# A change to a kernel

A Trainium2 kernel in Tile. Each change is traced through the code before it is run; then its result is given, and at the end why.

## The inputs

The reference program's inputs, by name, type and shape:

~~~text
x: float32 [1024, 512]
src: int32 [16384]
dst: int32 [16384]
L0_gnn_W: float32 [512, 512]
L0_gnn_b: float32 [512]
L0_gnn_diffusion_weights: float32 [4]
L0_ffn_router_w: float32 [64, 512]
L0_ffn_bias: float32 [64]
L0_ffn_shared_w_gate: float32 [2, 256, 512]
L0_ffn_shared_w_up: float32 [2, 256, 512]
L0_ffn_shared_w_down: float32 [2, 512, 256]
L0_ffn_w_gate: float32 [64, 256, 512]
L0_ffn_w_up: float32 [64, 256, 512]
L0_ffn_w_down: float32 [64, 512, 256]
L1_gnn_wc: float32 [512, 512]
L1_gnn_wn: float32 [512, 512]
L1_gnn_bias: float32 [512]
L1_ffn_gate_w: float32 [8, 512]
L1_ffn_w1: float32 [8, 256, 512]
L1_ffn_w2: float32 [8, 512, 256]
L1_ffn_w3: float32 [8, 256, 512]
L1_ffn_sw1: float32 [256, 512]
L1_ffn_sw2: float32 [512, 256]
~~~

## The kernel

This version passes the check below. Parts that the changes do not touch are left out, as marked.

~~~python
import math
from contextlib import ExitStack
import numpy as np
import concourse.bass as bass
import concourse.tile as tile
from concourse import mybir
from concourse.masks import make_identity
F32 = mybir.dt.float32
F16 = mybir.dt.float16
I32 = mybir.dt.int32
U32 = mybir.dt.uint32
AF = mybir.ActivationFunctionType
# ... lines 13 to 16 left out
P = 128
NTOK = 1024
D = 512
NT = 8
NE = 64
F = 256
CAP = 192
# ... lines 24 to 28 left out
XS = 16.0
WS = 64.0
PS = XS * WS
# ... lines 32 to 36 left out
class Kern:
    def __init__(self, tc, A, es, dbg=None):
        self.tc, self.nc, self.A, self.es, self.dbg = tc, tc.nc, A, es, dbg or {}
# ... lines 40 to 45 left out
    def setup(self):
        nc = self.nc
        self.cp = cp = self.pool("consts")
        self.sp = self.pool("small", bufs=4)
        pp = self.pool("psum", space=PSUM)
        self.bk = []
# ... lines 52 to 65 left out
        self.mhalf = cp.tile([P, 1], F32, name="mhalf")
        nc.vector.memset(self.mhalf, -0.5)
    def ln_stats(self, x):
        nc, sp = self.nc, self.sp
# ... lines 70 to 75 left out
        rs = sp.tile([P, 1], F32, name="ln_rs")
        nc.gpsimd.tensor_tensor(rs, ve, self.mhalf, ALU.pow)
        nb = sp.tile([P, 1], F32, name="ln_nb")
        nc.vector.scalar_tensor_tensor(nb, mv[:, 0:1], -1.0, rs, ALU.mult, ALU.mult)
        return rs, nb
    def ln_norm(self, out, x):
        rs, nb = self.ln_stats(x)
# ... lines 83 to 92 left out
    def split_w(self, wh, wl, w):
        nc = self.nc
        nc.scalar.activation(wh, w, AF.Copy, scale=WS)
        nc.vector.scalar_tensor_tensor(wl, w, WS, wh, ALU.mult, ALU.subtract)
# ... lines 97 to 115 left out
    def edges(self, gp, C):
        nc, A, tc = self.nc, self.A, self.tc
# ... lines 118 to 156 left out
        for g in range(NB // GB):
# ... lines 158 to 164 left out
            for b in range(g * GB, g * GB + GB, 2):
                bank = self.bk[2 + (b // 2) % 3]
# ... lines 167 to 196 left out
    def adjacency(self, gp, C, CT, B, rinv):
        nc, sp = self.nc, self.sp
        for j in range(NT):
            js = slice(j * P, (j + 1) * P)
# ... lines 201 to 205 left out
            for h in range(2):
                bank = self.bk[2 + (2 * j + h) % 4]
# ... lines 208 to 212 left out
    def edges_general(self, gp, C, flag):
# ... lines 214 to 216 left out
        with tc.If(nc.values_load(flag[0:1, 0:1], min_val=0, max_val=NEDGE) > 0):
            cd = self.dp.tile([P, NT, NTOK], F16, name="cd")
            src, dst = self.e0[:, :, 0], self.e0[:, :, 1]
# ... lines 220 to 252 left out
    def gnn0(self, xc, prefetch, x1_done):
        nc, A, tc = self.nc, self.A, self.tc
        with ExitStack() as left:
            ga = left.enter_context(tc.tile_pool(name="g0a", bufs=1))
            ch, cl = [ga.tile([P, NT, D], F16, name="ch0")], [ga.tile([P, NT, D], F16, name="cl0")]
            acc = ga.tile([P, NT, D], F32, name="acc")
            rs = ga.tile([P, NT, 2], F32, name="rs")
# ... lines 260 to 263 left out
            with tc.tile_pool(name="cnt", bufs=1, side="right") as cp:
                C = cp.tile([P, NT, NTOK], F16, name="C")
                with tc.tile_pool(name="edge", bufs=1, side="right") as ep:
                    self.flag = self.edges(ep, C)
                    W = ep.tile([P, 4, D], F32, name="W")
# ... lines 269 to 273 left out
                    for i in range(NT):
# ... lines 275 to 278 left out
                        bank = self.bk[6 + i % 2]
# ... lines 280 to 300 left out
            def step(k, i):
                a, b = k % 2, (k + 1) % 2
                ts = slice(i * P, (i + 1) * P)
                bank = self.bk[i % (4 if k < 2 else 3)]
                for j in range(NT):
                    nc.tensor.matmul(bank, B[:, j, ts], ch[a][:, j], start=(j == 0), stop=False)
                    nc.tensor.matmul(bank, B[:, j, ts], cl[a][:, j], start=False, stop=(j == NT - 1))
                if k < 2:
                    nc.scalar.activation(ch[b][:, i], bank, AF.Copy, scale=rinv[:, i:i + 1])
                    nc.vector.scalar_tensor_tensor(cl[b][:, i], bank, rinv[:, i:i + 1], ch[b][:, i],
                                                   ALU.mult, ALU.subtract)
                nc.vector.scalar_tensor_tensor(acc[:, i], bank, wr[:, k, i:i + 1], acc[:, i], ALU.mult, ALU.add)
                if k == 2:
                    nc.vector.scalar_tensor_tensor(xc[:, i], acc[:, i], 0.0, xc[:, i], ALU.max, ALU.add)
            with tc.tile_pool(name="g0c", bufs=1) as gc:
                ch.append(gc.tile([P, NT, D], F16, name="ch1"))
                cl.append(gc.tile([P, NT, D], F16, name="cl1"))
                for k in range(2):
                    for i in range(NT):
                        step(k, i)
            rp = self.rp.enter_context(tc.tile_pool(name="route", bufs=1, side="right"))
            for i in range(NT):
                step(2, i)
                x1_done(rp, i)
    def moe_persist(self, mp):
        self.nE = mp.tile([1, NE], I32, name="nE")
        self.idg = mp.tile([P, 2, NE], I32, name="idg")
        self.ids = mp.tile([P, 2, NE], I32, name="ids")
        self.G = mp.tile([P, 2, NE], F32, name="G")
        self.moe_consts(mp)
    def moe_setup(self, mp):
        nc, A = self.nc, self.A
        self.xs = self.dp.tile([NTOK, 2 * D], F16, name="xs")
        rw = mp.tile([P, 4, NE], F32, name="rw")
        nc.scalar.dma_start(rw, A["router"].rearrange("(c p) n -> p c n", p=P))
        self.rwh = mp.tile([P, 4, NE], F16, name="rwh")
        self.rwl = mp.tile([P, 4, NE], F16, name="rwl")
        self.split_w(self.rwh, self.rwl, rw)
        self.rb = self.bias_row(mp, "rb", A["rbias"])
        self.ioE = mp.tile([P, NE, TOPK], F16, name="ioE")
        nc.gpsimd.iota(self.ioE, pattern=[[1, NE], [0, TOPK]], base=0, channel_multiplier=0,
                       allow_small_or_imprecise_dtypes=True)
        self.ioC = mp.tile([P, CAP, TOPK], F16, name="ioC")
        nc.gpsimd.iota(self.ioC, pattern=[[1, CAP], [0, TOPK]], base=0, channel_multiplier=0,
                       allow_small_or_imprecise_dtypes=True)
        self.eq = mp.tile([P, NT, NE, TOPK], F16, name="eq")
    def moe_consts(self, mp):
        nc = self.nc
        self.tri = mp.tile([P, P], F16, name="tri")
        nc.gpsimd.memset(self.tri, 0.0)
        nc.gpsimd.affine_select(self.tri, self.tri, pattern=[[-1, P]], compare_op=ALU.is_ge, fill=1.0,
                                base=0, channel_multiplier=1)
        self.tid = mp.tile([P, NT], F32, name="tid")
        nc.gpsimd.iota(self.tid, pattern=[[P, NT]], base=1, channel_multiplier=1,
                       allow_small_or_imprecise_dtypes=True)
# ... lines 356 to 362 stand in the diff
        mv = sp.tile([P, 2], F32, name="ln_mv")
        nc.vector.bn_aggr(mv, st)
        ve = sp.tile([P, 1], F32, name="ln_ve")
        nc.vector.tensor_scalar(ve, mv[:, 1:2], 1e-5, 1.0 / (XS * XS), ALU.add, ALU.mult)
        rs = sp.tile([P, 1], F32, name="ln_rs")
# ... lines 368 to 373 stand in the diff
    def route(self, rp, x, i):
        nc, sp = self.nc, self.sp
        ts = slice(i * P, (i + 1) * P)
        xr = rp.tile([P, 2 * D], F16, name="xr", bufs=2)
        scr = rp.tile([P, D], F32, name="scr", bufs=2)
        self.ln_rows(x, xr, scr)
        nc.sync.dma_start(self.xs[ts, :], xr)
        tb = self.bk[4].bitcast(F16)
        for q in range(8):
            nc.tensor.transpose(tb[:, q * P:(q + 1) * P], xr[:, q * P:(q + 1) * P], self.id16)
        nc.scalar.activation(self.xT[:, :, ts], tb.rearrange("p (q n) -> p q n", q=8), AF.Copy)
        bank = self.bk[3 + 2 * (i % 2)]
        lg = bank[:, 0:NE]
# ... lines 387 to 392 left out
        nc.vector.tensor_scalar(nm, m8[:, 0:1], -1.0 / PS, None, ALU.mult)
        ex = sp.tile([P, NE], F32, name="ex", bufs=2)
        zs = sp.tile([P, 1], F32, name="zs")
        nc.scalar.activation(ex, lg, AF.Exp, bias=nm, scale=1.0 / PS, accum_out=zs)
# ... lines 397 to 403 left out
        nc.vector.tensor_tensor(eq, self.ioE, bc(idf.unsqueeze(1), [P, NE, TOPK]), ALU.is_equal)
        pre = bank[:, NE:2 * NE]
        for t in range(i + 1):
            for k in range(TOPK):
                nc.tensor.matmul(pre, self.tri if t == i else self.ones, self.eq[:, t, :, k],
# ... lines 409 to 413 left out
        nc.vector.tensor_scalar(p6, e8[:, :TOPK], rz, 1e-9, ALU.mult, ALU.add, accum_out=ps)
# ... lines 415 to 421 left out
        nc.vector.tensor_tensor(gl, g6, gh, ALU.subtract)
        R = rp.tile([P, 3, NE, TOPK], F16, name="R", bufs=2)
        nc.vector.tensor_scalar(R[:, 0], eq, self.tid[:, i:i + 1], None, ALU.mult)
        nc.gpsimd.tensor_tensor(R[:, 1], eq, bc(gh.unsqueeze(1), [P, NE, TOPK]), ALU.mult)
        nc.gpsimd.tensor_tensor(R[:, 2], eq, bc(gl.unsqueeze(1), [P, NE, TOPK]), ALU.mult)
        t0 = rp.tile([P, NE, TOPK], F16, name="t0", bufs=2)
# ... lines 428 to 434 left out
        for k in range(TOPK):
# ... lines 436 to 439 left out
            nc.tensor.matmul(self.bk[7][:CAP - P, :3 * NE].rearrange("p (r e) -> p r e", r=3), OS[:, P:, k], rr,
# ... lines 441 to 443 left out
    def lists(self, rp):
        nc = self.nc
        cn = self.bk[5][:, 2 * NE:3 * NE]
        for t in range(NT):
            for k in range(TOPK):
                nc.tensor.matmul(cn, self.ones, self.eq[:, t, :, k], start=(t == 0 and k == 0),
                                 stop=(t == NT - 1 and k == TOPK - 1))
        nc.vector.tensor_copy(self.nE, cn[0:1, :])
        for h in range(2):
            n = P if h == 0 else CAP - P
            b = self.bk[6 + h][:n, :]
            nc.vector.tensor_scalar(self.idg[:n, h], b[:, :NE], 1.0, 0.0, ALU.subtract, ALU.max)
            z = rp.tile([P, NE], F32, name="z", bufs=2)
            nc.vector.tensor_scalar(z[:n], b[:, :NE], 0.0, self.dump[:n, h:h + 1], ALU.is_equal, ALU.mult)
            nc.vector.scalar_tensor_tensor(self.ids[:n, h], z[:n], -1.0, b[:, :NE], ALU.add, ALU.add)
            g = rp.tile([P, NE], F32, name="g", bufs=2)
            nc.scalar.activation(g[:n], b[:, NE:2 * NE], AF.Copy)
            nc.vector.tensor_tensor(g[:n], g[:n], b[:, 2 * NE:3 * NE], ALU.add)
            nc.vector.tensor_scalar(self.G[:n, h], g[:n], 1.0 / (1024.0 * PS), None, ALU.mult)
    def acc_init(self, pool):
        nc = self.nc
        self.acc = [self.dp.tile([NTOK + CAP, D], F32, name=f"acc{k}") for k in range(2)]
        zero = pool.tile([P, 2 * D], F32, name="wf0", bufs=WF[0])[:, :D]
        nc.vector.memset(zero, 0.0)
        for a in self.acc:
            for i in range(NT):
                nc.sync.dma_start(a[i * P:(i + 1) * P, :], zero)
            nc.sync.dma_start(a[NTOK:NTOK + P, :], zero)
            nc.sync.dma_start(a[NTOK + P:NTOK + CAP, :], zero[:CAP - P])
    def shared_early(self, ep, xc, todo):
        nc = self.nc
        for q, (s, i) in enumerate(todo):
            bank, y = self.bk[q % 2], self.bk[2]
            x = [self.xT[:, c, i * P:(i + 1) * P] for c in range(8)]
            for k in range(2):
                o = bank[:, k * 2 * P:(k + 1) * 2 * P]
                self.gu_mm([o[:, :P], o[:, P:]], self.W[(0, NE + s), k], x, P)
            sg = ep.tile([P, 2 * P], F32, name="sge")
            nc.scalar.activation(sg, bank[:, :2 * P], AF.Silu, scale=1.0 / PS)
            h32 = ep.tile([P, 2 * P], F32, name="h32e")
            nc.vector.scalar_tensor_tensor(h32, bank[:, 2 * P:], XS / PS, sg, ALU.mult, ALU.mult)
            hh = ep.tile([P, 2 * P], F16, name="hhe")
            nc.vector.tensor_copy(hh, h32)
            hl = ep.tile([P, 2 * P], F16, name="hle")
            nc.gpsimd.tensor_tensor(hl, h32, hh, ALU.subtract)
            v = lambda t: [t[:, f * P:f * P + P] for f in range(2)]
            self.down_mm(y, v(hh), v(hl), self.W[(0, NE + s), 2])
            nc.vector.scalar_tensor_tensor(xc[:, i], y, 0.5 / PS, xc[:, i], ALU.mult, ALU.add)
    def wstart(self):
# ... lines 493 to 499 stand in the diff
                    self.wload(k)
    def wload(self, k):
        if not self.queue[k] or (self.hold and self.queue[k][0][0] in (1, "sw")):
            self.held.append(k)
            return
        a, e = key = self.queue[k].pop(0)
        if a in (0, 1):
            src = self.A[f"w{a}e"][e, :, k * 1024:k * 1024 + 1024]
        else:
            src = self.A[a][:, e * 1024:e * 1024 + 1024]
        wf = self.wp.tile([P, 1024], F32, name=f"wf{k}", bufs=WF[k])
# ... lines 511 to 520 stand in the diff
                self.wconv((0, NE + s), k, [pool.tile([P, 1024], F16, name=f"s{h}{s}{k}") for h in "hl"])
    def wcn_conv(self, q):
        d = [self.sh.tile([P, 1024], F16, name=f"s{h}0{q}") for h in "hl"]
        self.wconv(("wcn", q), q % 2, d)
    def wresume(self):
        held, self.hold, self.held = self.held, False, []
        for k in held:
            self.wload(k)
    def gu_mm(self, outs, w, xts, n):
        wh, wl = w
        for f in range(2):
            for c in range(4):
                s = slice(c * F + f * P, c * F + f * P + P)
                self.mm3(outs[f], wh[:, s], wl[:, s], xts[c], xts[4 + c], c == 0, c == 3)
    def down_mm(self, y, hh, hl, w):
        wh, wl = w
        for f in range(2):
            d = slice(f * D, f * D + D)
            self.nc.tensor.matmul(y, hh[f], wh[:, d], start=f == 0, stop=False)
            self.nc.tensor.matmul(y, hh[f], wl[:, d], start=False, stop=False)
            self.nc.tensor.matmul(y, hl[f], wh[:, d], start=False, stop=f == 1)
    def gather_tiles(self, pool):
        self.GL, self.xas, self.xbs = 4, [], []
        for n, l, m in ((P, self.xas, self.GL), (CAP - P, self.xbs, self.GL - 1)):
            for k in range(m):
                t = pool.tile([n, 2 * D], F16, name=f"x{n}_{k}", bufs=1)
                self.nc.vector.memset(t, 0.0)
                l.append(t)
    def moe(self, ep, xc, units, L):
        nc, tc = self.nc, self.tc
        final = "out" in L
        NU = len(units)
        order = [e for kind, e in units if kind == "e"]
        nxt = {e: order[k + 1] if k + 1 < len(order) else None for k, e in enumerate(order)}
        xas, xbs, GL = self.xas, self.xbs, self.GL
        W, lay = self.W, L["layer"]
        XG, XR, XT, SG, H, Y = {}, {}, {}, {}, {}, {}
# ... lines 558 to 561 left out
        def expert(fn):
            def f(u, *a):
                kind, e = unit(u)
                if kind == "e":
                    fn(u, e, *a)
            return f
        def anyunit(fn):
            def f(u, *a):
                kind, e = unit(u)
                if kind:
                    fn(u, kind, e, *a)
# ... lines 573 to 576 left out
        def pieces(u):
# ... lines 578 to 587 left out
            while not todo and extra and len(out) < 3:
                key, k = extra[0]
# ... lines 590 to 597 left out
            NV[u] = nc.tensor.value_load(L["nE"][0:1, e:e + 1], min_val=0, max_val=NTOK)
        @expert
        def countp(u, e):
            NP[u] = nc.gpsimd.value_load(L["nE"][0:1, e:e + 1], min_val=0, max_val=NTOK)
# ... lines 602 to 613 left out
        ROWS = self.dbg.get("rows", ((32, 64, 96, P), (32, 64)))
        COLS = self.dbg.get("cols", (64, 96, P, 160, CAP))
        def rows(v, fa, fc):
# ... lines 617 to 620 left out
        def gather(u, e):
            k, j = order.index(e) % GL, order.index(e) % (GL - 1)
            def one(t, h, n):
                self.T(("gath", u), nc.gpsimd.indirect_dma_start(
                    out=t[:n], out_offset=None, in_=L["xs"],
                    in_offset=bass.IndirectOffsetOnAxis(ap=L["idg"][:n, h, e:e + 1], axis=0)))
            rows(NP[u], lambda n: one(xas[k], 0, n), lambda n: one(xbs[j], 1, n))
            XG[u] = (xas[k], xbs[j])
        @expert
        def gatherx(u, e):
            if not final:
                return
            k = order.index(e) % 2
            def one(t, h, n):
                nc.gpsimd.indirect_dma_start(
                    out=t[:n], out_offset=None, in_=L["base"],
                    in_offset=bass.IndirectOffsetOnAxis(ap=L["idg"][:n, h, e:e + 1], axis=0))
            rows(NP[u], lambda n: one(xras[k], 0, n), lambda n: one(xrbs[k], 1, n))
            XR[u] = (xras[k], xrbs[k])
# ... lines 640 to 654 left out
        def evacC(u, e):
            t = XT[u][:, :, P:]
            v = tb[:, :512].rearrange("p (q n) -> p q n", q=8)
            with tc.If(NA[u] > P) as c:
                nc.scalar.activation(t, v, AF.Copy)
            with c.Else():
                nc.scalar.activation(t[:, :, :1], v[:, :, :1], AF.Copy)
        @anyunit
        def gate_up(u, kind, e):
            banks = self.bk[2 * (u % 2):2 * (u % 2) + 2]
# ... lines 665 to 671 stand in the diff
            def body(n):
                for b, w in zip(banks, ws):
                    self.gu_mm([b[:, f * m:f * m + n] for f in range(2)], w, [t[:, :n] for t in x], n)
            if kind == "s":
                body(P)
                return
            tiers(NV[u], COLS, body)
        @anyunit
        def silu(u, kind, e):
            bg = self.bk[2 * (u % 2)]
            n = 2 * CAP if kind == "e" else 2 * P
            sg = ep.tile([P, 2 * CAP], F32, name="sg")
            fn = AF.Gelu if final and kind == "s" else AF.Silu
            self.T(("silu", u), nc.scalar.activation(sg[:, :n], bg[:, :n], fn, scale=1.0 / PS))
            SG[u] = sg
        @anyunit
        def hprod(u, kind, e):
            bu = self.bk[2 * (u % 2) + 1]
            n = 2 * CAP if kind == "e" else 2 * P
            if final and kind == "s":
                sg = SG.pop(u)
                hh = ep.tile([P, 2 * CAP], F16, name="hh", bufs=3)
                nc.vector.tensor_scalar(hh[:, :n], sg[:, :n], XS, None, ALU.mult)
                hl = ep.tile([P, 2 * CAP], F16, name="hl", bufs=3)
                nc.vector.scalar_tensor_tensor(hl[:, :n], sg[:, :n], XS, hh[:, :n], ALU.mult, ALU.subtract)
                H[u] = (hh, hl)
                return
            h32 = ep.tile([P, 2 * CAP], F32, name="h32")
            self.T(("h32", u), nc.vector.scalar_tensor_tensor(h32[:, :n], bu[:, :n], XS / PS, SG.pop(u)[:, :n],
                                                              ALU.mult, ALU.mult))
            hh = ep.tile([P, 2 * CAP], F16, name="hh", bufs=3)
# ... lines 703 to 705 left out
        def hlow(u, kind, e):
            if final and kind == "s":
                return
            h32, hh = H[u]
            n = 2 * CAP if kind == "e" else 2 * P
            hl = ep.tile([P, 2 * CAP], F16, name="hl", bufs=3)
            eng = nc.gpsimd if kind == "e" else nc.vector
            self.T(("hl", u), eng.tensor_tensor(hl[:, :n], h32[:, :n], hh[:, :n], ALU.subtract))
            H[u] = (hh, hl)
        @anyunit
# ... lines 716 to 722 stand in the diff
        def downC(u, e):
            hh, hl = H.pop(u)
            w = W.pop(((lay, e), 2))
            y = self.bk[5][:CAP - P]
            v = lambda t: [t[:, f * CAP + P:f * CAP + CAP] for f in range(2)]
            with tc.If(NV[u] > P) as c:
                self.down_mm(y, v(hh), v(hl), w)
# ... lines 730 to 733 left out
        def yout(u, kind, e):
            if kind == "s":
                i = e[1]
                sc = 1.0 if final else 0.5
                nc.vector.scalar_tensor_tensor(xc[:, i], self.bk[4], sc / PS, xc[:, i], ALU.mult, ALU.add)
                if final:
                    nc.sync.dma_start(L["base"][i * P:(i + 1) * P, :], xc[:, i])
                return
            ys = ep.tile([P, D], F32, name="ys0", bufs=3)
            if final:
                nc.vector.scalar_tensor_tensor(ys, self.bk[4], 1.0 / PS, XR[u][0], ALU.mult, ALU.add)
            else:
                self.T(("ys", u), nc.scalar.activation(ys, self.bk[4], AF.Copy, scale=L["G"][:, 0, e:e + 1]))
            Y[u] = ys
# ... lines 748 to 754 stand in the diff
                nc.scalar.activation(ys[:, :1], self.bk[5][:CAP - P, :1], AF.Copy, scale=g)
            Y[u] = (Y[u], ys)
        @expert
        def scatter(u, e):
            k = order.index(e)
# ... lines 760 to 774 stand in the diff
        if final:
            for k in range(2):
                for n, l in ((P, xras), (CAP - P, xrbs)):
                    t = ep.tile([n, D], F32, name=f"r{n}_{k}", bufs=1)
                    nc.gpsimd.memset(t, 0.0)
                    l.append(t)
# ... lines 781 to 788 stand in the diff
        counta(0)
        counta(1)
        trans(0)
        transC(0)
        evac(0)
        evacC(0)
        count(1)
        for u in range(NU + 3):
            count(u + 2)
            counta(u + 2)
            trans(u + 1)
            down(u - 2)
# ... lines 801 to 811 stand in the diff
                    silu(u)
                if e[0] == "wcn":
                    self.wcn_conv(e[1])
                else:
                    self.wconv(e, q)
            if len(todo_now) < 3:
# ... lines 818 to 825 stand in the diff
    def counts(self, gp):
        nc = self.nc
        cps = self.bk[5]
        for i in range(NT):
            for j in range(NT):
                nc.tensor.matmul(cps[:, i:i + 1], self.CT[:, j, i * P:(i + 1) * P], self.ones[:, 0:1],
                                 start=(j == 0), stop=(j == NT - 1))
        ct = gp.tile([P, NT], F32, name="ct")
        nc.vector.tensor_tensor(ct, cps[:, :NT], self.cres, ALU.add)
        nc.vector.reciprocal(self.cinv, ct)
        nc.vector.tensor_scalar(self.cinv, self.cinv, 1.0 / CS, None, ALU.mult)
    def gnn1_init(self, sc):
        self.sc = sc
        self.b1 = sc.tile([P, D], F32, name="b1")
        self.nc.sync.dma_start(self.b1, self.A["b1"].partition_broadcast(P))
        self.g1 = {}
    def g1_load(self, i):
# ... lines 843 to 845 left out
        self.g1["a", i] = t
    def g1_x(self, xc, i):
        nc = self.nc
        x, t = xc[:, i], self.g1.pop(("a", i))
        (nc.vector if i < 2 else nc.gpsimd).tensor_tensor(x, x, t[:, :D], ALU.add)
        nc.vector.tensor_tensor(x, x, t[:, D:], ALU.add)
        xn = self.sc.tile([P, D], F32, name="scr", bufs=2)
        self.ln_norm(xn, x)
        self.g1["n", i] = xn
    def g1_t(self, i):
        xn, bank = self.g1.pop(("n", i)), self.bk[6 + i % 2]
        for c in range(4):
            self.nc.tensor.transpose(bank[:, c * P:(c + 1) * P], xn[:, c * P:(c + 1) * P], self.id32)
    def g1_split(self, i):
        nc = self.nc
        v = self.bk[6 + i % 2].rearrange("p (c n) -> p c n", c=4)
        xh, xl = [self.sc.tile([P, 4, P], F16, name=f"xT{h}1", bufs=2) for h in "hl"]
        nc.scalar.activation(xh, v, AF.Copy, scale=XS)
        nc.vector.scalar_tensor_tensor(xl, v, XS, xh, ALU.mult, ALU.subtract)
        self.g1["x", i] = xh, xl
    def g1_mm(self, xc, i):
        xh, xl = self.g1.pop(("x", i))
        for o, q in zip(self.bk[2 * (i % 2):], (0, 2)):
            for c in range(4):
                wh, wl = [w[:, c % 2 * D:c % 2 * D + D] for w in self.W[("wcn", q + c // 2), c // 2]]
                self.mm3(o, xh[:, c], xl[:, c], wh, wl, c == 0, c == 3)
        self.nc.gpsimd.tensor_tensor(xc[:, i], xc[:, i], self.b1, ALU.add)
    def g1_out(self, xc, i):
        nc = self.nc
        if i % 2 == 0:
            n = [f"s{h}1{i // 2}" if i < 6 else f"b{h}" for h in "hl"]
            p = self.sh if i < 6 else self.sc
            self.g1["b", i // 2] = [p.tile([P, 2 * D], F16, name=m) for m in n]
        al, be = self.bk[2 * (i % 2)], self.bk[2 * (i % 2) + 1]
        bh, bl = self.beta(i)
        nc.vector.scalar_tensor_tensor(xc[:, i], al, 1.0 / PS, xc[:, i], ALU.mult, ALU.add)
        nc.scalar.activation(bh, be, AF.Copy, scale=CS / PS)
        nc.vector.scalar_tensor_tensor(bl, be, CS / PS, bh, ALU.mult, ALU.subtract)
    def beta(self, j):
# ... lines 885 to 890 stand in the diff
        if ok(s + 1):
            self.g1_t(s + 1)
        if ok(s):
            self.g1_mm(xc, s)
        if ok(s - 1):
            self.g1_out(xc, s - 1)
        if ok(s + 1):
            self.g1_split(s + 1)
        if ok(s + 2):
# ... lines 900 to 914 stand in the diff
        with tc.If(nc.values_load(self.flag[0:1, 0:1], min_val=0, max_val=NEDGE) > 0):
            for i in range(NT):
                r = gp.tile([P, NTOK], F16, name="xr", bufs=2)
                nc.sync.dma_start(r, self.resid[:, i])
                tb = self.bk[7].bitcast(F16)
                for j in range(NT):
                    nc.tensor.transpose(tb[:, j * P:(j + 1) * P], r[:, j * P:(j + 1) * P], self.id16)
                rT = gp.tile([P, NTOK], F16, name="xr", bufs=2)
                nc.vector.tensor_copy(rT, tb)
                bank = self.bk[6]
                for j in range(NT):
                    for q, b in enumerate(self.beta(j)):
                        nc.tensor.matmul(bank, rT[:, j * P:(j + 1) * P], b, start=j + q == 0, stop=j + q == NT)
                nc.vector.scalar_tensor_tensor(xc[:, i], bank, self.cinv[:, i:i + 1], xc[:, i], ALU.mult, ALU.add)
    def ffn1_setup(self, mp):
        nc, A = self.nc, self.A
        self.xs1 = self.dp.tile([NTOK, 2 * D], F16, name="xs1")
        self.base1 = self.dp.tile([NTOK, D], F32, name="base1")
        rw = mp.tile([P, 4, 8], F32, name="rw1")
        nc.sync.dma_start(rw, A["router1"].rearrange("(c p) n -> p c n", p=P))
        self.rw1 = (mp.tile([P, 4, 8], F16, name="rw1h"), mp.tile([P, 4, 8], F16, name="rw1l"))
        self.split_w(*self.rw1, rw)
        self.eq1 = mp.tile([P, NT, 8], F16, name="eq1")
        self.sl1 = mp.tile([P, NT], F32, name="sl1")
        self.R1 = mp.tile([P, NT, 8], F16, name="R1")
        self.nE1 = mp.tile([P, 8], I32, name="nE1")
# ... lines 941 to 950 stand in the diff
        nc, xr, tb = self.nc, self.g1.pop(("r", i)), self.bk[4].bitcast(F16)
        for q in range(8):
            nc.tensor.transpose(tb[:, q * P:(q + 1) * P], xr[:, q * P:(q + 1) * P], self.id16)
        nc.scalar.activation(self.xT[:, :, i * P:(i + 1) * P], tb.rearrange("p (q n) -> p q n", q=8), AF.Copy)
    def r1_logits(self, i):
        nc, sp = self.nc, self.sp
# ... lines 957 to 963 left out
        nc.vector.max(m8, ls)
        i8 = sp.tile([P, 8], U32, name="i8")
        nc.vector.max_index(i8, m8, ls)
        idf = sp.tile([P, 1], F32, name="idf1")
        nc.vector.tensor_copy(idf, i8[:, 0:1])
        nc.vector.tensor_scalar(self.eq1[:, i], self.iota[:, :8], idf, None, ALU.is_equal)
# ... lines 970 to 976 stand in the diff
        nc.vector.scalar_tensor_tensor(t0, pre, 1.0, self.eq1[:, i], ALU.mult, ALU.mult,
                                       accum_out=self.sl1[:, i:i + 1])
        OS = self.sc.tile([P, CAP], F16, name="OS1", bufs=2)
# ... lines 980 to 986 stand in the diff
            mx = sp.tile([P, 1], F32, name="mx1")
            nc.vector.tensor_reduce(mx, cn, AX.X, ALU.max)
            nc.vector.tensor_copy(self.most1, mx)
    def r1_lists(self, i):
        nc, OS = self.nc, self.g1.pop(("s", i))
        nc.tensor.matmul(self.bk[6][:, :8], OS[:, :P], self.R1[:, i], start=i == 0, stop=i == NT - 1)
        nc.tensor.matmul(self.bk[7][:CAP - P, :8], OS[:, P:], self.R1[:, i], start=i == 0, stop=i == NT - 1)
        if i == NT - 1:
            for h, b in enumerate((self.bk[6][:, :8], self.bk[7][:CAP - P, :8])):
# ... lines 996 to 1009 stand in the diff
        z = sp.tile([P, 8], F32, name="z1")
        nc.vector.tensor_scalar(z[:n], b, 0.0, self.dump[:n, h:h + 1], ALU.is_equal, ALU.mult)
# ... lines 1012 to 1025 stand in the diff
        v = nc.values_load(self.most1[0:1, 0:1], min_val=0, max_val=NTOK)
        with tc.If(v > CAP):
            lo = rp.tile([P, 1], F32, name="lo1")
            nc.vector.memset(lo, float(CAP))
            with tc.For_i(0, 7, 1) as _:
                for i in range(NT):
                    s = sp.tile([P, 1], F32, name="sr")
                    nc.vector.tensor_tensor(s, self.sl1[:, i:i + 1], lo, ALU.subtract)
# ... lines 1034 to 1036 left out
                idg = rp.tile([P, 8], I32, name="idgr")
                ids = rp.tile([P, 8], I32, name="idsr")
                self.list1(idg, ids, self.bk[6][:, :8], 0)
                for e in range(8):
                    w = []
                    for k in range(3):
                        wf = rp.tile([P, 1024], F32, name="wfr")
                        nc.sync.dma_start(wf, L["w"][e, :, k * 1024:k * 1024 + 1024])
                        wh = rp.tile([P, 1024], F16, name=f"whr{k}")
                        wl = rp.tile([P, 1024], F16, name=f"wlr{k}")
                        self.split_w(wh, wl, wf)
                        w.append((wh, wl))
                    xg = rp.tile([P, 2 * D], F16, name="xgr")
                    xb = rp.tile([P, D], F32, name="xbr")
                    for t, src in ((xg, L["xs"]), (xb, L["base"])):
                        nc.gpsimd.indirect_dma_start(out=t, out_offset=None, in_=src,
                                                     in_offset=bass.IndirectOffsetOnAxis(ap=idg[:, e:e + 1], axis=0))
# ... lines 1054 to 1061 left out
                    nc.scalar.activation(sg, self.bk[0][:, :2 * P], AF.Silu, scale=1.0 / PS)
                    h32 = rp.tile([P, 2 * P], F32, name="h32r")
                    nc.vector.scalar_tensor_tensor(h32, self.bk[1][:, :2 * P], XS / PS, sg, ALU.mult, ALU.mult)
                    hh = rp.tile([P, 2 * P], F16, name="hhr")
                    hl = rp.tile([P, 2 * P], F16, name="hlr")
                    nc.vector.tensor_copy(hh, h32)
                    nc.vector.tensor_tensor(hl, h32, hh, ALU.subtract)
                    v2 = lambda t: [t[:, f * P:f * P + P] for f in range(2)]
                    self.down_mm(self.bk[2], v2(hh), v2(hl), w[2])
                    ys = rp.tile([P, D], F32, name="ysr")
                    nc.vector.scalar_tensor_tensor(ys, self.bk[2], 1.0 / PS, xb, ALU.mult, ALU.add)
                    nc.gpsimd.indirect_dma_start(
                        out=L["out"], out_offset=bass.IndirectOffsetOnAxis(ap=ids[:, e:e + 1], axis=0), in_=ys,
                        in_offset=None, bounds_check=NTOK - 1, oob_is_err=False)
                nc.vector.tensor_scalar(lo, lo, float(P), None, ALU.add)
def build(tc, A, dbg=None):
    nc = tc.nc
    with ExitStack() as es:
        K = Kern(tc, A, es, dbg)
        K.setup()
        K.dp = K.pool("dram", space=DRAM)
        main = K.pool("main")
        xc = main.tile([P, NT, D], F32, name="xc")
        for i in range(NT):
            nc.scalar.dma_start(xc[:, i], A["x"][i * P:(i + 1) * P, :])
        K.cres = main.tile([P, NT], F32, name="cres")
        nc.vector.memset(K.cres, 0.0)
        K.cinv = main.tile([P, NT], F32, name="cinv")
# ... lines 1090 to 1092 left out
        K.ctd = K.dp.tile([P, NT, NTOK], F16, name="ctd")
        shx = es.enter_context(ExitStack())
        K.rp = es.enter_context(ExitStack())
        def prefetch():
# ... lines 1097 to 1099 left out
            K.sh = shx.enter_context(tc.tile_pool(name="sh", bufs=1, side="right"))
            K.xT = K.sh.tile([P, 8, NTOK], F16, name="xT")
            K.shared_conv(K.sh)
            K.moe_setup(K.rp.enter_context(tc.tile_pool(name="rc", bufs=1, side="right")))
        K.gnn0(xc, prefetch, lambda rp, i: K.route(rp, xc[:, i], i))
        K.wq = K.pool("wq")
        L0 = dict(layer=0, nE=K.nE, idg=K.idg, ids=K.ids, G=K.G, xs=K.xs)
        for e, k in ((0, 0), (0, 1), (1, 0), (1, 1), (0, 2)):
            K.wconv((0, e), k)
        n0, n1, n2 = K.dbg.get("ns", (8, 4, 4))
        todo = [(0, i) for i in range(NT)] + [(1, i) for i in range(NT)]
        gx = es.enter_context(ExitStack())
        K.gather_tiles(gx.enter_context(tc.tile_pool(name="gx", bufs=1)))
        with tc.tile_pool(name="se", bufs=2) as se:
            K.shared_early(se, xc, todo[:n0])
# ... lines 1115 to 1118 left out
        for e in range(NE):
            units.append(("e", e))
            if mid and e % (56 // n1) == 56 // n1 - 1:
                units.append(("s", mid.pop(0)))
        units += [("s", q) for q in todo[n0 + n1:]]
        es.enter_context(tc.manual_schedule())
        L0["extra"] = [(("wcn", q), q % 2) for q in range(4)]
        off = len(units) + K.dbg.get("off", 1)
        L0["tail"] = lambda u: K.g1_step(xc, u - off) if u - off >= -2 else None
        with tc.tile_pool(name="ep", bufs=2) as ep:
            K.moe(ep, xc, units, L0)
# ... lines 1130 to 1136 stand in the diff
                K.wresume()
# ... lines 1138 to 1150 stand in the diff
        with tc.tile_pool(name="rest", bufs=1) as rp:
            K.ffn1_rest(rp)
def host(inputs):
    g = {k: np.asarray(v) for k, v in inputs.items()}
    a = {}
    a["x"] = g["x"]
    a["edges"] = np.concatenate([np.stack([g["src"], g["dst"]], 1).astype(np.int32, copy=False),
# ... lines 1158 to 1162 left out
    a["rbias"] = g["L0_ffn_bias"].reshape(1, NE)
# ... lines 1164 to 1166 left out
    lay = lambda w: w.transpose(0, 2, 1).reshape(w.shape[0], -1, P, w.shape[1]).transpose(0, 2, 1, 3).reshape(
        w.shape[0], P, -1)
    a["w0e"] = np.concatenate([lay(wg), lay(wu), lay(wd)], 2)
    a["wcn"] = np.concatenate([lay(g[k].T[None])[0] for k in ("L1_gnn_wc", "L1_gnn_wn")], 1)
    a["b1"] = g["L1_gnn_bias"].reshape(D)
    a["router1"] = np.ascontiguousarray(g["L1_ffn_gate_w"].T)
    a["w1e"] = np.concatenate([lay(g["L1_ffn_w1"]), lay(g["L1_ffn_w3"]), lay(g["L1_ffn_w2"])], 2)
    a["sw"] = np.concatenate([lay(g["L1_ffn_sw1"][None])[0], lay(g["L1_ffn_sw2"][None])[0]], 1)
    return a
def kernel(**inputs):
# ... lines 1177 to 1179 left out
    arrays, A = {}, {}
    for name, a in host(inputs).items():
        arrays[f"in_{name}_dram"] = a
        A[name] = nc.dram_tensor(f"in_{name}_dram", a.shape, mybir.dt.from_np(a.dtype), kind="ExternalInput").ap()
    A["o"] = nc.dram_tensor("out_0_dram", (NTOK, D), F32, kind="ExternalOutput").ap()
    with tile.TileContext(nc, schedule_with_timeline_sim=True) as tc:
        build(tc, A)
    r = run_bass_kernel_spmd(nc, [arrays], core_ids=[0])
    return r.results[0]["out_0_dram"]
~~~

## The check

Each version is built for the chip and then run in the instruction-level simulator with its race detector on. The run must end, and the outputs must be finite and agree with the reference within bounds. A version can fail by a data race, a semaphore race, a deadlock, NaN or inf, wrong values, a read of memory that it has not written, or a refusal by the build. The simulator fills memory that was never written with NaN and refuses most reads of bytes that still belong to an earlier tile. Tile gives a tile its slot at its first write; tiles of one tag take their slots in the order in which the code first writes them, while other ready work may be reordered; a deadlock over slots is found when the kernel is built.

## Change 1, to the kernel above

~~~diff
--- before.py
+++ after.py
@@ -356,7 +356,7 @@
         self.dump = mp.tile([P, 2], F32, name="dump")
         nc.gpsimd.iota(self.dump, pattern=[[P, 2]], base=NTOK + 1, channel_multiplier=1,
                        allow_small_or_imprecise_dtypes=True)
-    def ln_rows(self, x, xr, scr):
+    def ln_scaled(self, x):
         nc, sp = self.nc, self.sp
         st = sp.tile([P, 6], F32, name="ln_st")
         nc.vector.bn_stats(st, x)
@@ -368,6 +368,10 @@
         nc.gpsimd.tensor_tensor(rs, ve, self.mhalf, ALU.pow)
         nb = sp.tile([P, 1], F32, name="ln_nb")
         nc.vector.scalar_tensor_tensor(nb, mv[:, 0:1], -1.0, rs, ALU.mult, ALU.mult)
+        return rs, nb
+    def ln_rows(self, x, xr, scr, stats=None):
+        nc = self.nc
+        rs, nb = stats or self.ln_scaled(x)
         nc.scalar.activation(xr[:, :D], x, AF.Identity, bias=nb, scale=rs)
         nc.scalar.activation(scr, x, AF.Identity, bias=nb, scale=rs)
         nc.gpsimd.tensor_tensor(xr[:, D:], scr, xr[:, :D], ALU.subtract)
@@ -493,7 +497,7 @@
         e0, e1 = [(0, e) for e in (NE, NE + 1, *range(NE))], [(1, e) for e in range(8)]
         self.queue = [e0 + [("wcn", 0), ("wcn", 2)] + e1, e0 + [("wcn", 1), ("wcn", 3)] + e1,
                       e0 + [("sw", 0), ("sw", 1)] + e1]
-        self.raw, self.W, self.held, self.hold = {}, {}, [], True
+        self.raw, self.W, self.low, self.held, self.hold = {}, {}, [], [], True
         for n in range(max(WF)):
             for k in range(3):
                 if n < WF[k]:
@@ -511,10 +515,19 @@
         self.nc.sync.dma_start(wf, src)
         self.raw[key, k] = wf
     def wconv(self, key, k, dst=None):
+        self.wconv_hi(key, k, dst)
+        self.wconv_lo()
+    def wconv_hi(self, key, k, dst=None):
         wh, wl = dst or [self.wq.tile([P, 1024], F16, name=f"w{h}{k}", bufs=WQ[k]) for h in "hl"]
-        self.split_w(wh, wl, self.raw.pop((key, k)))
+        self.nc.scalar.activation(wh, self.raw[key, k], AF.Copy, scale=WS)
         self.W[key, k] = (wh, wl)
-        self.wload(k)
+        self.low.append((key, k))
+    def wconv_lo(self):
+        for key, k in self.low:
+            wh, wl = self.W[key, k]
+            self.nc.vector.scalar_tensor_tensor(wl, self.raw.pop((key, k)), WS, wh, ALU.mult, ALU.subtract)
+            self.wload(k)
+        self.low = []
     def shared_conv(self, pool):
         for s in range(2):
             for k in range(3):
@@ -665,7 +678,7 @@
             if kind == "s":
                 s, i = e
                 x = [self.xT[:, q, i * P:(i + 1) * P] for q in range(8)]
-                ws, m = ([W["sw", 0]] if final else [W[(0, NE + s), k] for k in range(2)]), P
+                ws, m = ([W[("sw", 0), 2]] if final else [W[(0, NE + s), k] for k in range(2)]), P
             else:
                 x = [XT[u][:, q] for q in range(8)]
                 ws, m = [W.pop(((lay, e), k)) for k in range(2)], CAP
@@ -716,7 +729,7 @@
         def down(u, kind, e):
             hh, hl = H[u]
             m = CAP if kind == "e" else P
-            w = W[(lay, e), 2] if kind == "e" else W["sw", 1] if final else W[(0, NE + e[0]), 2]
+            w = W[(lay, e), 2] if kind == "e" else W[("sw", 1), 2] if final else W[(0, NE + e[0]), 2]
             v = lambda t: [t[:, f * m:f * m + P] for f in range(2)]
             self.down_mm(self.bk[4], v(hh), v(hl), w)
         @expert
@@ -748,7 +761,11 @@
         @expert
         def youtC(u, e):
             ys = ycs[order.index(e) % 2]
-            g = 1.0 / PS if final else L["G"][:CAP - P, 1, e:e + 1]
+            if final:
+                nc.vector.scalar_tensor_tensor(ys, self.bk[5][:CAP - P], 1.0 / PS, XR[u][1], ALU.mult, ALU.add)
+                Y[u] = (Y[u], ys)
+                return
+            g = L["G"][:CAP - P, 1, e:e + 1]
             with tc.If(NA[u] > P) as c:
                 nc.scalar.activation(ys, self.bk[5][:CAP - P], AF.Copy, scale=g)
             with c.Else():
@@ -760,15 +777,15 @@
             def one(a, ys, h, n):
                 off = bass.IndirectOffsetOnAxis(ap=L["ids"][:n, h, e:e + 1], axis=0)
                 if final:
-                    nc.gpsimd.indirect_dma_start(out=L["out"], out_offset=off, in_=ys[:n], in_offset=None,
-                                                 bounds_check=NTOK - 1, oob_is_err=False)
+                    d = nc.gpsimd.indirect_dma_start(out=L["out"], out_offset=off, in_=ys[:n], in_offset=None,
+                                                     bounds_check=NTOK - 1, oob_is_err=False)
+                    tc.declare_no_dep(d.ins, group="rows", reason="every token's row is written once")
+                    tc.add_to_no_dep_group("rows", d.ins)
                     return
                 self.T(("scat", u), nc.gpsimd.indirect_dma_start(
                     out=self.acc[a % 2], out_offset=off, in_=ys[:n], in_offset=None, compute_op=ALU.add))
             ya, yc = Y.pop(u)
             def onec(n):
-                if final:
-                    nc.gpsimd.tensor_tensor(yc[:n], yc[:n], XR[u][1][:n], ALU.add)
                 one(k + 1, yc, 1, n)
             rows(NP[u], lambda n: one(k, ya, 0, n), onec)
         xts, ycs, xras, xrbs = [], [], [], []
@@ -781,8 +798,9 @@
         for k in range(2):
             xts.append(ep.tile([P, 8, CAP], F16, name=f"xt{k}", bufs=1))
             ycs.append(ep.tile([CAP - P, D], F32, name=f"yc{k}", bufs=1))
+        lead = L.get("lead", GL)
         hook, tail = L.get("hook", lambda u: None), L.get("tail", lambda u: None)
-        for u in range(GL):
+        for u in range(lead):
             countp(u)
             gather(u)
         count(0)
@@ -801,11 +819,11 @@
             transC(u + 1)
             downC(u - 2)
             gate_up(u)
-            hook(u)
             evac(u + 1)
             yout(u - 2)
             youtC(u - 2)
             evacC(u + 1)
+            hook(u)
             todo_now = pieces(u)
             for k, (e, q) in enumerate(todo_now):
                 if k == 2:
@@ -818,8 +836,8 @@
                 silu(u)
             hprod(u)
             hlow(u - 1)
-            countp(u + GL)
-            gather(u + GL)
+            countp(u + lead)
+            gather(u + lead)
             gatherx(u - 1)
             scatter(u - 2)
             tail(u)
@@ -885,6 +903,9 @@
         return [t[:, j % 2 * D:j % 2 * D + D] for t in self.g1["b", j // 2]]
     def g1_step(self, xc, s):
         ok = lambda i: 0 <= i < NT
+        if s == NT:
+            t = self.sp.tile([P, 1], F32, name="gl1")
+            self.nc.scalar.activation(t, self.mhalf, AF.Gelu)
         if s == -2:
             for i in range(3):
                 self.g1_load(i)
@@ -900,15 +921,15 @@
             self.g1_x(xc, s + 2)
         if s > -2 and ok(s + 4):
             self.g1_load(s + 4)
-    def gamma(self, xc, i):
+    def gamma(self, xc, i, js):
         nc = self.nc
         ts = slice(i * P, (i + 1) * P)
-        bank = self.bk[i % 4]
-        for j in range(NT):
+        bank = self.bk[i % 3]
+        for j in js:
             for q, b in enumerate(self.beta(j)):
                 nc.tensor.matmul(bank, self.CT[:, j, ts], b, start=j + q == 0, stop=j + q == NT)
     def gamma_out(self, xc, i):
-        self.nc.vector.scalar_tensor_tensor(xc[:, i], self.bk[i % 4], self.cinv[:, i:i + 1], xc[:, i],
+        self.nc.vector.scalar_tensor_tensor(xc[:, i], self.bk[i % 3], self.cinv[:, i:i + 1], xc[:, i],
                                             ALU.mult, ALU.add)
     def gnn1_resid(self, gp, xc):
         nc, tc = self.nc, self.tc
@@ -941,10 +962,10 @@
         self.most1 = mp.tile([P, 1], I32, name="most1")
         self.idg1 = mp.tile([P, 2, 8], I32, name="idg1")
         self.ids1 = mp.tile([P, 2, 8], I32, name="ids1")
-    def r1_norm(self, x, i):
+    def r1_norm(self, x, i, stats):
         xr = self.sc.tile([P, 2 * D], F16, name="xr", bufs=2)
         scr = self.sc.tile([P, D], F32, name="scr", bufs=2)
-        self.ln_rows(x, xr, scr)
+        self.ln_rows(x, xr, scr, stats)
         self.nc.sync.dma_start(self.xs1[i * P:(i + 1) * P, :], xr)
         self.g1["r", i] = xr
     def r1_trans(self, i):
@@ -970,7 +991,7 @@
         nc.vector.tensor_scalar(self.R1[:, i], self.eq1[:, i], self.tid[:, i:i + 1], None, ALU.mult)
     def r1_slots(self, i):
         nc, sp = self.nc, self.sp
-        pre = self.bk[5][:, 8:16]
+        pre = self.bk[3][:, 8:16]
         for t in range(i + 1):
             nc.tensor.matmul(pre, self.tri if t == i else self.ones, self.eq1[:, t], start=(t == 0), stop=(t == i))
         t0 = sp.tile([P, 8], F32, name="t01")
@@ -980,7 +1001,7 @@
         nc.vector.tensor_scalar(OS, self.iota[:, :CAP], self.sl1[:, i:i + 1], None, ALU.is_equal)
         self.g1["s", i] = OS
         if i == NT - 1:
-            cn = self.bk[5][:, 16:24]
+            cn = self.bk[3][:, 16:24]
             for t in range(NT):
                 nc.tensor.matmul(cn, self.ones, self.eq1[:, t], start=(t == 0), stop=(t == NT - 1))
             nc.vector.tensor_copy(self.nE1, cn)
@@ -996,14 +1017,24 @@
                 self.list1(self.idg1[:, h], self.ids1[:, h], b, h)
     def g1_route(self, xc, g):
         ok = lambda i: 0 <= i < NT
+        def stage(lag, f):
+            for i in (g - lag, g - lag - 1):
+                if ok(i) and (i == g - lag) == (i < NT - 1):
+                    f(i)
+        stage(5, self.r1_lists)
+        stage(4, self.r1_slots)
+        stage(3, self.r1_logits)
+        if ok(g - 1):
+            self.r1_norm(xc[:, g - 1], g - 1, self.g1.pop(("ln", g - 1)))
+        self.wconv_lo()
         if ok(g):
-            self.gamma(xc, g)
-        for lag, f in ((5, self.r1_lists), (4, self.r1_slots), (3, self.r1_logits), (2, self.r1_trans)):
-            if ok(g - lag):
-                f(g - lag)
+            self.gamma(xc, g, range(NT // 2))
+        stage(2, self.r1_trans)
+        self.prefetch1()
         if ok(g):
+            self.gamma(xc, g, range(NT // 2, NT))
             self.gamma_out(xc, g)
-            self.r1_norm(xc[:, g], g)
+            self.g1["ln", g] = self.ln_scaled(xc[:, g])
     def list1(self, idg, ids, b, h):
         nc, sp, n = self.nc, self.sp, b.shape[0]
         nc.vector.tensor_scalar(idg[:n], b, 1.0, 0.0, ALU.subtract, ALU.max)
@@ -1012,14 +1043,14 @@
         nc.vector.scalar_tensor_tensor(ids[:n], z[:n], -1.0, b, ALU.add, ALU.add)
     def ffn1_prefetch(self, sw):
         todo = [("sw", q) for q in range(2)] + [((1, e), k) for e in range(max(WQ)) for k in range(3) if e < WQ[k]]
-        def step(n):
+        def step(n=1):
+            self.wconv_lo()
             for _ in range(min(n, len(todo))):
                 key, k = todo.pop(0)
                 if key == "sw":
-                    self.wconv((key, k), 2, [sw.tile([P, 1024], F16, name=f"sw{h}{k}") for h in "hl"])
-                    self.W["sw", k] = self.W.pop(((key, k), 2))
+                    self.wconv_hi((key, k), 2, [sw.tile([P, 1024], F16, name=f"sw{h}{k}") for h in "hl"])
                 else:
-                    self.wconv(key, k)
+                    self.wconv_hi(key, k)
         return step
     def ffn1_rest(self, rp):
         nc, tc, sp, L = self.nc, self.tc, self.sp, self.L1
@@ -1130,7 +1161,7 @@
         x2p = K.pool("x2p")
         K.CT = K.sh.tile([P, NT, NTOK], F16, name="xT")
         K.xT = x2p.tile([P, 8, NTOK], F16, name="xT1")
-        prefetch1 = K.ffn1_prefetch(x2p)
+        K.prefetch1 = K.ffn1_prefetch(x2p)
         for s in range(len(units) + 3 - off, NT + 1):
             K.g1_step(xc, s)
             if s == 4:
@@ -1138,13 +1169,12 @@
                 for j in range(NT):
                     nc.sync.dma_start(K.CT[:, j], K.ctd[:, j])
             if s > 4:
-                prefetch1(1)
+                K.prefetch1()
         K.gnn1_resid(K.sc, xc)
         for g in range(NT):
             K.g1_route(xc, g)
-            prefetch1(1)
         shx.close()
-        L1 = K.L1 = dict(layer=1, w=A["w1e"], nE=K.nE1, idg=K.idg1, ids=K.ids1, xs=K.xs1, base=K.base1, out=A["o"])
+        L1 = K.L1 = dict(layer=1, lead=3, w=A["w1e"], nE=K.nE1, idg=K.idg1, ids=K.ids1, xs=K.xs1, base=K.base1, out=A["o"])
         L1["hook"] = lambda u: K.g1_route(xc, NT + u)
         with tc.tile_pool(name="ep1", bufs=2) as ep:
             K.moe(ep, xc, [("s", ("g", i)) for i in range(NT)] + [("e", e) for e in range(8)], L1)
~~~

### Trace

1. Hunks in order:
 - `ln_rows` is split into `ln_scaled` (sp tags `ln_rs`, `ln_nb`) and an apply part.
 - `wconv` is split into `wconv_hi` and `wconv_lo`, with list `self.low`.
 - Keys `W["sw", k]` become `W[("sw", k), 2]` in `gate_up` and `down`.
 - `youtC` (final) reads all of `bk[5][:64]` and `XR[u][1]`, and the add leaves `onec`.
 - Final scatters join the no-dep group "rows".
 - `lead` replaces `GL` as the gather distance, 3 in layer 1.
 - `hook(u)` moves after `evacC`.
 - A `gl1` activation runs at `s == NT`.
 - `gamma` works in halves on banks 0 to 2.
 - `r1_slots` moves from bank 5 to bank 3.
 - `g1_route` is reordered with `stage`.
 - The prefetch is called from inside `g1_route`.

2. Deferred norm statistics. Can the `ln_rs` slot be reused before `r1_norm` reads it? `small` has `bufs=4`. `ln_scaled(g)` ends route g, and `r1_norm(g-1, pop(("ln", g-1)))` in the next route comes before the next `ln_scaled`. One set is held at a time. For i = 7 the statistics are made at g=7 and used at g=8 in `hook(0)`; `xc[:, 7]` is changed by `yout` only at u=9. `route` passes no stats and gets the old chain.

3. Weight keys and deferred low halves. `wconv_hi(("sw", 0), 2, ...)` stores `W[("sw", 0), 2]`, the key `gate_up` reads; `down` likewise takes `("sw", 1), 2`. `raw` is read by the high half and popped only in the low half. `wload(k)` follows the pop, so the next load is requested after the slot's last reader is written. `step` calls `wconv_lo()` before its next high half, so even with one `wf` slot the next raw entry exists by then.

4. Can a weight be used before its low half? Prefetch calls: s = 5, 6, 7, 8 give four, routes 0 to 7 eight, hooks more. sw0 gets its high half at s=5 and low half at s=6; sw1 at s=6 and s=7. Expert 0's three pieces are third to fifth: high at s=7, s=8, g=0, last low half at g=1. The twelfth high half (g=7) is closed by `self.wconv_lo()` in `hook(0)`, before the first expert `gate_up` at u=8. `WQ` is not printed, but the old code made exactly twelve calls, so its prefetch converted at most ten expert pieces. In layer 0, `wconv` still empties `low` at once.

5. The stage schedule. `(i == g - lag) == (i < NT - 1)` runs i < 7 at g = i + lag, and i = 7 at g = lag + 8. For i = 0: norm g=1, trans 2, logits 3, slots 4, lists 5. For i = 6: 7, 8, 9, 10, 11. For i = 7: norm 8, trans 10, logits 11, slots 12, lists 13, that is hooks u = 0, 2, 3, 4, 5. No stage runs twice or is missed. `xT` for tile 7 is ready at u=2 and read by `gate_up(7)` at u=7. `xr` with `bufs=2` holds tiles g-2 and g-1 at most, since tile g-3 was transposed one route earlier. `OS1` is taken by lists before slots writes a new one.

6. Does the later finish of lists overtake the gathers? With lead 3, `countp(8)` and `gather(8)` stand in iteration u=5, after `hook(u)`, where `r1_lists(7)` fills `idg1` and `ids1`. `nE1` is ready at u=4; `count(8)` and `counta(8)` come at u=6. A lead of 4 would have read at u=4; `lead=3` closes it. `xbs[n % 3]` for order n was last transposed one iteration earlier.

7. PSUM banks. Gamma's halves keep one open group in bank 0, 1 or 2 across `r1_trans`, which uses bank 4; the prefetch has no matmul. The Trainium skill's PSUM page says a starting matmul clears the whole bank for its quadrants, but the gamma bank has no other start in between. Bank 3 holds `pre` and `cn`, each a complete group before its read. Units 0 to 7 use one `ws`, so `zip` takes only bank 0 or 2; bank 3 is first wanted by u=9, after slots end at u=4. The bank of `r1_logits` is in left-out lines, but its change of neighbour cannot interleave, since stages are issued whole.

8. Bank 4 under the moved hook. At u=2: `down(0)` writes bank 4, `yout(0)` reads it, then the hook's `r1_trans(7)` transposes into it and ScalarE copies out; `down(1)` follows at u=3. With the old hook position the transposes would have destroyed unit 0's result; the move after `yout` settles that. Banks 6 and 7 finish at u=5, before `trans(8)` at u=7.

9. `youtC` now reads the full bank 5 without the `If`. Is it stale when the count is at most 128? `downC` writes all only under `NV[u] > P`; its other arm is left out, and the old else read one column. `bk` tiles are made once in `setup`, so the bytes do not change owner. `adjacency` takes `self.bk[2 + (2 * j + h) % 4]`, which includes bank 5, with two halves per row tile of NTOK, suggesting a full 512 columns, though the writing lines are unprinted. Layer 0's `downC` also fills it for any expert above 128. Stale rows go no further: the second scatter is governed by `rows`, and empty slots carry ids from 1025 up, dropped by `bounds_check=NTOK - 1`. Residual doubt: finite content of bank 5.

10. Operands there: one PSUM input, one SBUF input `XR[u][1]` starting at partition 0, fp32 output; legal on VectorE. `XR[u]` is set by `gatherx(u)` at iteration u+1, and `youtC(u)` runs at u+2. `xrbs` are zeroed at the start.

11. Unordered final scatters. Do two write one row? Layer 1 takes only `i8[:, 0:1]`, one expert per token and one slot, so in-range ids are disjoint; padding is out of range. `ffn1_rest` scatters are not in the group and remain ordered. How the builder treats the group inside an `If` is not shown.

12. `gl1`: ScalarE Gelu of -0.5 into a spare `[P, 1]` tile, finite and never read; small space growth.

13. Weighing: no printed line gives a certain failure. The riskiest new access is the unconditional bank-5 read, closed for the output by `bounds_check` and by the earlier full writes; next comes the scatter group, closed by one slot per token. The forecast is that the check will be passed.

Verdict before the run: it passes the check (chance of passing: 77 in 100).

### Result

The version passed the check.

## Why change 1 passed

A near version read memory that it had not written, or went out of bounds:

~~~text
RuntimeError: Attempt to read data for sbuf tensor idg1_138 (id: 29) accessed memory that's uninitialized
~~~

From that version to this one (the hunks that bear on the fault; 5 others are left out):

~~~diff
--- before.py
+++ after.py
@@ -795,6 +799,7 @@
             xts.append(ep.tile([P, 8, CAP], F16, name=f"xt{k}", bufs=1))
             ycs.append(ep.tile([CAP - P, D], F32, name=f"yc{k}", bufs=1))
+        lead = L.get("lead", GL)
         hook, tail = L.get("hook", lambda u: None), L.get("tail", lambda u: None)
-        for u in range(GL):
+        for u in range(lead):
             countp(u)
             gather(u)
@@ -832,6 +837,6 @@
             hprod(u)
             hlow(u - 1)
-            countp(u + GL)
-            gather(u + GL)
+            countp(u + lead)
+            gather(u + lead)
             gatherx(u - 1)
             scatter(u - 2)
@@ -1166,5 +1175,5 @@
             K.g1_route(xc, g)
         shx.close()
-        L1 = K.L1 = dict(layer=1, w=A["w1e"], nE=K.nE1, idg=K.idg1, ids=K.ids1, xs=K.xs1, base=K.base1, out=A["o"])
+        L1 = K.L1 = dict(layer=1, lead=3, w=A["w1e"], nE=K.nE1, idg=K.idg1, ids=K.ids1, xs=K.xs1, base=K.base1, out=A["o"])
         L1["hook"] = lambda u: K.g1_route(xc, NT + u)
         with tc.tile_pool(name="ep1", bufs=2) as ep:
~~~

The riskiest place is the first expert gather of layer 1. Units 0 to 7 are shared, so expert 0 is unit 8. Its indices `L["idg"][:n, h, e:e + 1]` live in `idg1`, which is written only by `self.list1(self.idg1[:, h], ...)` under `if i == NT - 1` in `r1_lists`.

The new `stage` delays tile 7 by one extra route. `stage(5, self.r1_lists)` runs i = 7 at g = 13, which is `hook(5)`. `hook(u)` stands before `gather(u + lead)` in an iteration. With `lead=3`, `gather(8)` falls in u = 5, after the lists.

The near version wrote `gather(u + GL)`, with `GL` 4, so `gather(8)` stood in u = 4, one iteration before the only write. Its message names `idg1_138` as uninitialized. It does not name the reading instruction; `gather(8)` is the likely one, since `gatherx(8)` comes only at u = 9. `countp(8)` at u = 4 was not exposed: `hook(4)` had already filled `nE1`.

The rule is from the code and the message: Tile orders conflicting accesses as the code writes them, so a read written before the only write meets unwritten bytes. Layer 0 keeps distance 4 safely, because `L.get("lead", GL)` falls back to `GL` and its lists are complete before `moe`. On a chip the near version would take whatever bytes stood there as row indices (not run).

The trace in hindsight. The forecast was right. Step 6 decided it: it puts the lists at u = 5, and its "A lead of 4 would have read at u=4" is the near version's failure. Step 13 ranked other accesses as riskier.

Step 5, "holds tiles g-2 and g-1 at most, since tile g-3 was transposed one route earlier", is false at g = 10: tile 7 is g-3 and is transposed in that same route. At most two tiles are still held.

Step 9, "ids from 1025 up", is false: `dump` starts at NTOK + 1 = 1025, but `ids` adds -1.0, so they start at 1024, still above 1023.

Steps 4, 7, 8 and 9 rested partly on left-out lines (`WQ`, `pieces`, some banks, the bank 5 writers). The pass settles their doubts for the simulator and these inputs only.

To carry over. When a pipeline stage is delayed by one step, recount at which iteration its last tile is written and compare that with the prefetch distance of each reader of the finished table, here `idg1` against `gather(u + lead)`.
